# A change to a kernel

A Trainium2 kernel in raw Bass. Each change is traced through the code before it is run; then its result is given, and at the end why.

## The inputs

From the reference program:

~~~python
kernel_name = 'mk_seq_postln_d1_jaxref_r8_00c926'
~~~

The reference program's inputs, by name, type and shape:

~~~text
L0_attn_src: float32 [4, 1024, 128]
L0_attn_ln1_g: float32 [128]
L0_attn_ln1_b: float32 [128]
L0_attn_ln2_g: float32 [128]
L0_attn_ln2_b: float32 [128]
L0_attn_W1: float32 [128, 512]
L0_attn_b1: float32 [512]
L0_attn_W2: float32 [512, 128]
L0_attn_b2: float32 [128]
L0_ffn_w_q: float32 [128, 2048]
L0_ffn_bn_gamma: float32 [2048]
L0_ffn_bn_beta: float32 [2048]
L0_ffn_keys: float32 [8, 32, 2, 128]
L0_ffn_down_embed: float32 [1024, 128]
L0_ffn_up_embed: float32 [1024, 128]
~~~

## The kernel

This version passes the check below. Parts that the changes do not touch are left out, as marked.

~~~python
import itertools
from contextlib import ExitStack
import concourse.bass as bass
from concourse import mybir
ALU = mybir.AluOpType
ACT = mybir.ActivationFunctionType
AX_X = mybir.AxisListType.X
F32 = mybir.dt.float32
BF16 = mybir.dt.bfloat16
F16 = mybir.dt.float16
P = 128
HEADS = 16
DH = 8
W = 32
WIN = 3 * W
GROUPS = 4
BLOCKS = P // W
VW = DH + 1
FF = 512
FC = FF // P
PK_HEADS = 8
KEYS = 32
TOPK = 8
EXPERTS = KEYS * KEYS
EC = EXPERTS // P
PH = 2 * PK_HEADS
EPS = 1e-5
TERMS = 4
CANDS = 28
GROUP = KEYS // 4
QB = 3
Q_SPLIT = (slice(0, 3 * QB), slice(3 * QB, PH))
MASKED = -1e30
SLACK = 2.0 ** -21
TABLES = "natural_log_exp_and_others"
def attention_and_product_keys(nc, x, x_wrapped, xT_wrapped, ln1_g, ln1_b, ln2_g, ln2_b, w1, b1, w2, b2, w_q, w_qT,
                               gamma, beta, keysT, downT, up, out):
    tokens = x.shape[0]
    NT = tokens // P
    NQ = NT // 4
    PAIRS = NT // 2
    T = xT_wrapped.shape[1]
    ROWS = 100
    FIRST_ROW = 28
    KEY_COLS = 2 * P + 2 * W
    PART = HEADS * KEY_COLS
    CHUNKS = ((0, 2), (2, 4), (4, 8), (8, 12), (12, 16))
    COLS = [slice(2 * P * lo, 2 * P * (hi - 1) + KEY_COLS) for lo, hi in CHUNKS]
    WIDTH = [cols.stop - cols.start for cols in COLS]
    with ExitStack() as ctx:
        def sb(name, shape, dt=F32):
            return ctx.enter_context(nc.sbuf_tensor(name, shape, dt))
        def sem(name):
            return ctx.enter_context(nc.semaphore(name))
        def two(name, shape, dt=F32):
            return [sb(f"{name}{p}", shape, dt) for p in range(2)]
        def two_sems(name):
            return [sem(f"{name}{p}") for p in range(2)]
        ps = ctx.enter_context(nc.psum_tensor("ps", [P, 8, 512], F32))
        terms = nc.dram_tensor("terms", (PAIRS, 5 * DH, PART), BF16, kind="Internal").ap()
        ident = sb("ident", [P, P])
        ident_bf = sb("ident_bf", [P, P], BF16)
        ones = sb("ones", [P, P])
        zeros = sb("zeros", [P, P + 1], BF16)
        minus_half = sb("minus_half", [P, 16])
        fold4 = sb("fold4", [P, W])
        spread4 = sb("spread4", [W, P])
        band = sb("band", [W, WIN])
        mask = sb("mask", [P, 5 * BLOCKS * WIN], BF16)
        ln1_g_col = sb("ln1_g_col", [P, 1])
        ln1_b_col = sb("ln1_b_col", [P, 1])
        b2_col = sb("b2_col", [P, 1])
        out_bias = sb("out_bias", [P, 1])
        ln2_g_all = sb("ln2_g_all", [P, P])
        ln2_b_all = sb("ln2_b_all", [P, P])
        b1_col = sb("b1_col", [P, FC])
        w1_sb = sb("w1_sb", [P, FF])
        w2_sb = sb("w2_sb", [P, FC, P])
        wq_sb = sb("wq_sb", [P, PH * P])
        wqT_sb = sb("wqT_sb", [P, PH, P])
        keysT_sb = sb("keysT_sb", [P, PH, KEYS])
        gamma_sb = sb("gamma_sb", [P, PH])
        beta_sb = sb("beta_sb", [P, PH])
# ... lines 84 to 94 left out
        TILE_KEYS = P + 2 * W
# ... lines 96 to 106 left out
        SCORES = GROUPS * BLOCKS * WIN
        PADDED = GROUPS * BLOCKS * P
# ... lines 109 to 149 left out
        w_sim = tile_rows[:, 2048:2560]
        c_rows = sb("c_rows", [P, PH * KEYS], BF16)
        row_heads = sb("row_heads", [P, P], BF16)
        xT_tile = two("xT_tile", [P, P])
        top = two("top", [P, PH, TOPK])
        top_rel = sb("top_rel", [P, PH, TOPK])
        r3 = prod[:, 0:4, :]
        cand = sb("cand", [P, PK_HEADS, CANDS])
        best = two("best", [P, PK_HEADS, TOPK])
        best_exp = two("best_exp", [P, PK_HEADS, TOPK])
        z = sb("z", [P, PK_HEADS])
        rz = two("rz", [P, PK_HEADS])
        limits = two("limits", [P, PK_HEADS, 10])
        rel_exp = [tile_rows[:, 2560 + 512 * p:3072 + 512 * p].rearrange("p (a k h) -> p a k h", a=2, h=PK_HEADS) for p in range(2)]
        def halves(flat):
            return [flat[:, p * EXPERTS:(p + 1) * EXPERTS] for p in range(2)]
        left = [v.rearrange("p (i h l) -> p i h l", i=KEYS, h=PK_HEADS) for v in halves(wqT_sb[:].rearrange("p a d -> p (a d)"))]
        right = [v.rearrange("p (j h l) -> p j h l", j=KEYS, h=PK_HEADS) for v in halves(wq_sb[:])]
        leftT = [v.rearrange("p (r i s) -> p r s i", i=KEYS, s=2) for v in halves(hidT[:].rearrange("p c i -> p (c i)"))]
        rightT_flat = halves(r1_x1[:].rearrange("p a b c -> p (a b c)"))
        rightT = [v.rearrange("p (r j s) -> p r s j", j=KEYS, s=2) for v in rightT_flat]
        blocks_of = [arena[:, p * 4 * EXPERTS:(p + 1) * 4 * EXPERTS].rearrange("p (q r j s) -> p q r s j", q=4, j=KEYS, s=2)
                     for p in range(2)]
        blocks_flat = [arena[:, p * 4 * EXPERTS:(p + 1) * 4 * EXPERTS].rearrange("p (q x) -> p q x", q=4) for p in range(2)]
# ... lines 174 to 223 left out
        bias_summed = sem("bias_summed")
        x1T_b2_done = sem("x1T_b2_done")
        x1T_done = sem("x1T_done")
        x1T_copied = sem("x1T_copied")
        ff1_done = sem("ff1_done")
        relu_done = sem("relu_done")
        ff2_done = sem("ff2_done")
        x3_done = sem("x3_done")
        x3_kept = sem("x3_kept")
        x3T_done = sem("x3T_done")
        x3T_copied = sem("x3T_copied")
        gram_done = sem("gram_done")
        r2_normed = sem("r2_normed")
        r2_scaled = sem("r2_scaled")
        r3_done = sem("r3_done")
        moment_ready = sem("moment_ready")
        z_banks = sem("z_banks")
        prod_done = sem("prod_done")
        q_step = sem("q_step")
        q_var_done = sem("q_var_done")
        q_rstd_done = sem("q_rstd_done")
        keys_ready = sem("keys_ready")
        c_row_done = sem("c_row_done")
        w_sim_done = sem("w_sim_done")
        c_step = sem("c_step")
        w_sim_copied = sem("w_sim_copied")
        blocks_zeroed = sem("blocks_zeroed")
        xT_in = two_sems("xT_in")
        down_done = sem("down_done")
        gelu_done = sem("gelu_done")
        sim_done = sem("sim_done")
        top_done = sem("top_done")
        rel_done = sem("rel_done")
        relexp_done = sem("relexp_done")
        top_step = sem("top_step")
        cand_ready = sem("cand_ready")
        best_done = sem("best_done")
        bestexp_done = sem("bestexp_done")
        z_done = sem("z_done")
        rz_done = sem("rz_done")
        theta_done = sem("theta_done")
        limits_done = sem("limits_done")
        edges_done = sem("edges_done")
        masked = sem("masked")
        scaled = sem("scaled")
        right_ready = sem("right_ready")
        classes_done = sem("classes_done")
        left_ready = sem("left_ready")
        rightT_done = sem("rightT_done")
        leftT_done = sem("leftT_done")
        blocks_in = two_sems("blocks_in")
        outer_done = sem("outer_done")
        gated_done = sem("gated_done")
        up_done = sem("up_done")
        eps_ready = sem("eps_ready")
        limits_set = sem("limits_set")
        d_mean = sem("d_mean")
        d_square = sem("d_square")
        d_var = sem("d_var")
        d_rstd = sem("d_rstd")
        d_shift = sem("d_shift")
        out_ready = sem("out_ready")
        stored = two_sems("stored")
        N_WEIGHTS = 8
        N_LATE = 7
        block = ctx.enter_context(nc.Block())
        def need(eng, s, n):
            if not isinstance(n, int) or n > 0:
                eng.wait_ge(s, n)
        def hold(eng):
            eng.sem_inc(seq, 1)
        def over_pairs(eng, n, body):
            body(0, True, False)
            with eng.Fori(1, n - 1) as i:
                body(i, False, False)
            body(n - 1, False, True)
        def bcast(ap, dim, n):
            wide = ap.unsqueeze(dim)
            return wide.broadcast_to([n if d == dim else size for d, size in enumerate(wide.shape)])
        def stretch(ap, n):
            return ap.broadcast_to(list(ap.shape[:-1]) + [n])
        def have(t):
            return not isinstance(t, int) or 0 <= t < NT
        def over_tiles(eng, body):
            for i in (-1, 0, 1):
                body(i)
            with eng.Fori(2, PAIRS - 2) as i:
                body(i)
            for i in (PAIRS - 2, PAIRS - 1, PAIRS):
                body(i)
        def tok(t, n=P):
            return bass.ds(t * P, n)
        @block.sync
        def _(sp):
# ... lines 318 to 329 left out
            def keep_terms(c):
                sp.wait_ge(x_split, c + 1)
                for i in range(*CHUNKS[c]):
                    src = x_terms[c][:, :, 2 * P * (i - CHUNKS[c][0]):2 * P * (i - CHUNKS[c][0]) + KEY_COLS]
                    for at, n in ((0, 3), (3, 2)):
                        dst = terms[i, DH * at:DH * (at + n)].rearrange("(a c) (h t) -> (c h) a t", a=n, t=KEY_COLS)
                        sp.dma_start(dst, src[:, 0:n]).then_inc(terms_out[c], 16)
            def rows(i):
                u = i % 2
                for flat, step in ((q_flat[u], 0), (k_flat[u], DH)):
                    at = terms[i, 0:1]
                    sp.dma_start(flat[FIRST_ROW:ROWS], bass.AP(at.tensor, at.offset, [[PART, 3 * DH], [step * PART, 3],
                                                                                      [1, PART]])
                                 ).then_inc(rows_in[u], 16)
            def x_load(j, u, n=4):
                need(sp, mid_ready, 2 * (j - 1))
                at = x_wrapped[bass.ds(2 * j * P, P), :]
                sp.dma_start(x_pair[u][:, 0:n], bass.AP(at.tensor, at.offset, [[P, P], [2 * W * P, n], [1, P]])
                             ).then_inc(x_in[u], 16)
# ... lines 349 to 374 left out
            def b2_loads(i, first, last):
                for q in range(2):
                    n = 2 * i + q
                    need(sp, xlnb_ready, n - 1)
                    sp.dma_start(x4[q][:], x[bass.ds(n * 512, 512), :].rearrange("(a p) d -> p a d", p=P)
                                 ).then_inc(x4_in[q], 16)
                if first:
                    for dst, src in weights:
                        sp.dma_start(dst, src).then_inc(late_in, 16)
# ... lines 384 to 386 left out
            def x_columns(t, p):
                need(sp, sim_done, t - 1)
                hold(sp)
                sp.dma_start(xT_tile[p][:], xT[:, tok(t)]).then_inc(xT_in[p], 16)
            def fill_blocks(t, p):
                sp.wait_ge(rightT_done, t + 1)
                hold(sp)
                need(sp, outer_done, 2 * (t - 1))
                hold(sp)
                for q in range(4):
                    rows = slice(32 * q, 32 * q + 32)
                    sp.dma_start(blocks_flat[p][rows, q], rightT_flat[p][rows]).then_inc(blocks_in[p], 16)
            def store(t, p):
                sp.wait_ge(out_ready, t + 1)
                hold(sp)
                sp.dma_start(out[tok(t), :], out_tile[p][:]).then_inc(stored[p], 16)
            x_columns(0, 0)
            def d_dma(i):
                for p in range(2):
                    t, o = 2 * i + p, 1 - p
                    if have(t + 3):
                        x_columns(t + 3, o)
                    if have(t - 3):
                        store(t - 3, o)
                    if have(t):
                        fill_blocks(t, p)
            over_tiles(sp, d_dma)
# ... lines 414 to 417 left out
        def _(pool):
# ... lines 419 to 422 left out
            for q in range(2):
                nc.gpsimd.memset(v_mid[q][:], 1.0)
                nc.gpsimd.memset(v_edge[q][:], 1.0)
                nc.gpsimd.memset(x3[q][:], 1.0)
                nc.gpsimd.memset(limits[q][:], 0.0)
            nc.gpsimd.memset(band[:], 0.0)
            nc.gpsimd.memset(ident[:], 0.0).then_inc(ident_ready, 1)
            pool.wait_ge(ident_ready, 1)
            nc.gpsimd.affine_select(out=ident[:], in_=ident[:], compare_op=ALU.not_equal, fill=1.0, base=0,
                                    pattern=[[-1, P]], channel_multiplier=1).then_inc(ident_ready, 1)
            nc.gpsimd.affine_select(out=band[:], in_=band[:], compare_op=ALU.is_ge, fill=MASKED, base=0,
                                    pattern=[[1, WIN]], channel_multiplier=-1).then_inc(band_ready, 1)
            pool.wait_ge(band_ready, 1)
            nc.gpsimd.affine_select(out=band[:], in_=band[:], compare_op=ALU.is_ge, fill=MASKED, base=2 * W,
                                    pattern=[[-1, WIN]], channel_multiplier=1).then_inc(band_ready, 1)
            for flat in (early, xT, hid_flat, prod_flat):
# ... lines 439 to 443 left out
            def heads_of(flat):
                return flat.rearrange("p (h d) -> p h d", d=DH)
            def edge_values(t, j, k):
                p, u = k % 2, (k // 2) % 2
                if p == 0:
                    pool.wait_ge(x_in[u], 16 * (j + 1 + k // 4))
                need(pool, pv_done, GROUPS * (t - 1))
                hold(pool)
                nc.gpsimd.tensor_copy(v_edge[p][:, :, 0:DH], heads_of(x_pair[u][:, 2 * p])).then_inc(edge_ready, 1)
            def mid_values(t, k):
                p, u = k % 2, (k // 2) % 2
                pool.wait_ge(edge_ready, t + 1)
                need(pool, r1_done, t - 1)
                hold(pool)
                nc.gpsimd.tensor_copy(v_mid[p][:, :, 0:DH], heads_of(x_pair[u][:, 2 * p + 1])).then_inc(mid_ready, 1)
            def copy_rows(t, j, k):
                p, u = k % 2, k // 2
                if p == 0:
                    pool.wait_ge(rows_in[u], 32 * (j + 1))
                need(pool, scores_done, GROUPS * (t - 1))
                hold(pool)
                at = p * (P // 2)
                nc.gpsimd.tensor_copy(q_words[p], q_pairs[u][:, :, at + W // 2:at + W // 2 + P // 2]).then_inc(rows_ready, 1)
                nc.gpsimd.tensor_copy(k_words[p], k_pairs[u][:, :, at:at + TILE_KEYS // 2]).then_inc(rows_ready, 1)
            def b1_operands(j, first, last):
                for k in range(4):
                    t = 4 * j + k
                    edge_values(t + 1, j, k + 1)
                    if not (last and k > 0):
                        copy_rows(t + 3, j + (k + 3) // 4, (k + 3) % 4)
                    if not (last and k == 3):
                        mid_values(t + 1, k + 1)
# ... lines 476 to 482 left out
            def rsqrt(k, lo, hi):
                pool.wait_ge(var_done, k + 1)
                hold(pool)
                nc.gpsimd.tensor_tensor(rstd[:, 4 * lo:4 * hi], var_eps[:, 4 * lo:4 * hi], minus_half[:, 4 * lo:4 * hi],
                                        ALU.pow).then_inc(rstd_done, 1)
            def ln3_shifts(n, k):
                pool.wait_ge(rstd_done, k + 1)
                hold(pool)
                nc.gpsimd.tensor_tensor(ln3_shift[:], minus_mean[:], rstd[:, 8:12], ALU.mult).then_inc(shift3_ready, 1)
            def x_and_bias(n, i, q):
                pool.wait_ge(x4_in[q], 16 * (i + 1))
                need(pool, r3_done, n - 1)
                hold(pool)
                nc.gpsimd.tensor_tensor(x_lnb[q][:], x4[q][:], bcast(ln2_b_all[:], 1, 4), ALU.add
                                        ).then_inc(xlnb_ready, 1)
            rsqrt(0, 1, 3)
            x_and_bias(0, 0, 0)
            pool.wait_ge(pv_done, GROUPS * NT)
            def b2_pool(i, first, last):
                for q in range(2):
# ... lines 503 to 509 left out
                    nc.gpsimd.tensor_copy(arena[:, bass.ds(n * EXPERTS, EXPERTS)].rearrange("p (a d) -> p a d", d=P),
                                          bcast(zeros[:, 0:P], 1, EC)).then_inc(blocks_zeroed, 1)
            over_pairs(pool, NQ // 2, b2_pool)
            rsqrt(2 * NQ + 1, 2, 3)
            ln3_shifts(NQ - 1, 2 * NQ + 1)
            for part, ks in enumerate(Q_SPLIT):
                pool.wait_ge(q_var_done, part + 1)
                hold(pool)
                nc.gpsimd.tensor_tensor(q_rstd[:, ks], q_var[:, ks], minus_half[:, ks], ALU.pow).then_inc(q_rstd_done, 1)
            def tops(t, p):
                pool.wait_ge(top_done, t + 1)
                need(pool, limits_set, t)
                hold(pool)
                nc.gpsimd.tensor_tensor(top_rel[:], top[p][:], stretch(top[p][:, :, 0:1], TOPK), ALU.subtract
                                        ).then_inc(top_step, 1)
                pool.wait_ge(top_step, t + 1)
                need(pool, best_done, t)
                hold(pool)
                xs, ys = top_rel[:, 0:PK_HEADS, :], top_rel[:, PK_HEADS:PH, :]
                nc.gpsimd.tensor_tensor(cand[:, :, 0:16].rearrange("p h (a b) -> p h a b", a=2),
                                        bcast(xs[:, :, 0:2], 3, TOPK), bcast(ys, 2, 2), ALU.add)
                nc.gpsimd.tensor_tensor(cand[:, :, 16:CANDS].rearrange("p h (a b) -> p h a b", b=2),
                                        bcast(xs[:, :, 2:TOPK], 3, 2), bcast(ys[:, :, 0:2], 2, TOPK - 2), ALU.add
                                        ).then_inc(cand_ready, 1)
            def thresholds(t, p):
                pool.wait_ge(best_done, t + 1)
                pool.wait_ge(limits_set, t + 1)
                hold(pool)
                theta = limits[p][:, :, 6:7]
                nc.gpsimd.tensor_scalar(theta, best[p][:, :, TOPK - 1:TOPK], 1.0 + SLACK, -SLACK, ALU.mult, ALU.add
                                        ).then_inc(theta_done, 1)
                pool.wait_ge(theta_done, t + 1)
                hold(pool)
                nc.gpsimd.tensor_tensor(limits[p][:, :, 5:9:3], stretch(theta, 2), limits[p][:, :, 2:5:2], ALU.subtract
                                        ).then_inc(limits_done, 1)
            def scale_exps(t, p):
                pool.wait_ge(rz_done, t + 1)
                pool.wait_ge(relexp_done, t + 1)
                hold(pool)
                ey = rel_exp[p][:, 1]
                nc.gpsimd.tensor_tensor(ey, ey, bcast(rz[p][:], 1, KEYS), ALU.mult).then_inc(scaled, 1)
            def scale_right(t, p):
                pool.wait_ge(scaled, t + 1)
                pool.wait_ge(masked, 2 * t + 1)
                hold(pool)
                nc.gpsimd.tensor_tensor(right[p], right[p], bcast(rel_exp[p][:, 1], 3, TERMS), ALU.mult
                                        ).then_inc(right_ready, 1)
            def classes(t, p):
                pool.wait_ge(masked, 2 * t + 2)
                hold(pool)
                nc.gpsimd.tensor_tensor(left[p][:, :, :, 0:TERMS - 1], left[p][:, :, :, 0:TERMS - 1],
                                        left[p][:, :, :, 1:TERMS], ALU.subtract).then_inc(classes_done, 1)
            def scale_left(t, p):
                pool.wait_ge(classes_done, t + 1)
                hold(pool)
                ex = rel_exp[p][:, 0]
                nc.gpsimd.tensor_tensor(left[p][:, :, :, 0:TERMS - 1], left[p][:, :, :, 0:TERMS - 1],
                                        bcast(ex, 3, TERMS - 1), ALU.mult).then_inc(left_ready, 1)
            def last_power(t):
                pool.wait_ge(d_var, t + 1)
                need(pool, out_ready, t)
                hold(pool)
                nc.gpsimd.tensor_tensor(rstd4[:], var4[:], minus_half[:, 0:1], ALU.pow).then_inc(d_rstd, 1)
            def d_pool(i):
                for p in range(2):
                    t, o = 2 * i + p, 1 - p
                    if have(t):
                        scale_exps(t, p)
                    if have(t - 3):
                        last_power(t - 3)
                    if have(t):
                        scale_right(t, p)
                    if have(t + 1):
                        tops(t + 1, o)
                    if have(t):
                        classes(t, p)
                    if have(t + 1):
                        thresholds(t + 1, o)
                    if have(t):
                        scale_left(t, p)
            over_tiles(pool, d_pool)
            last_power(NT - 1)
        @block.tensor
        def _(pe):
            pe.wait_ge(ident_ready, 2)
            pe.wait_ge(consts_ready, 3)
            pe.wait_ge(band_ready, 2)
            nc.tensor.matmul(ps[:, 2, 0:WIN], spread4[:], band[:], start=True, stop=True).then_inc(band_spread, 1)
            pe.wait_ge(mask_ready, 3)
            def scores(t, i, p, half):
                groups = (2 * half, 2 * half + 1)
                mask_at = bass.ds((i % 4 + p) * (BLOCKS * WIN), BLOCKS * WIN)
                if half == 0:
                    pe.wait_ge(rows_ready, 2 * (t + 1))
# ... lines 604 to 612 left out
                def edges_of(columns):
                    return columns.rearrange("p (b s c) -> p b s c", s=3, c=W)[:, :, 0:3:2]
# ... lines 615 to 642 left out
            def attn_out(t, p, copied):
                pe.wait_ge(norm_done, 2 * t + 2)
                pe.wait_ge(pt_copied, copied)
                for h in range(4):
                    for b in range(BLOCKS):
                        place = ps[32 * b:32 * b + 32, 4, 0:P].rearrange("p (g h d) -> p h g d", g=GROUPS, h=4)
                        mm = nc.tensor.matmul(place[:, h], ident[:, 32 * h:32 * h + 32], heads_out[p][:, :, b, :],
                                              start=True, stop=True)
                mm.then_inc(attn_done, 1)
# ... lines 652 to 669 left out
            def y1_transpose(n, q):
                pe.wait_ge(y1_done, n + 1)
                need(pe, x1T_b2_done, n)
                for a in range(4):
                    mm = nc.tensor.transpose(ps[:, 0, a * P:(a + 1) * P], y1[q][:, a, :], ident[:])
                mm.then_inc(x1T_done, 1)
            def hidden_products(n):
                pe.wait_ge(x1T_copied, n + 1)
                for c in range(FC):
                    need(pe, relu_done, FC * n + c - 1)
                    nc.tensor.matmul(ps[:, 1 + c % 2, :], w1_sb[:, c * P:(c + 1) * P], x1T[:], start=True, stop=True
                                     ).then_inc(ff1_done, 1)
# ... lines 682 to 702 left out
            def gram_products(n, q):
                pe.wait_ge(x3_done, n + 1)
                for a in range(4):
                    mm = nc.tensor.matmul(ps[:, 5, 0:P + 1], x3[q][:, a, 0:P], x3[q][:, a, :], start=False, stop=True,
                                          skip_group_check=True)
                mm.then_inc(gram_done, 1)
            def x3_transpose(n, q):
                need(pe, x3T_copied, n)
                for a in range(4):
                    mm = nc.tensor.transpose(ps[:, 4, a * P:(a + 1) * P], x3[q][:, a, 0:P], ident[:])
                mm.then_inc(x3T_done, 1)
            def b2_pe(i, first, last):
                for q in range(2):
                    n = 2 * i + q
                    more = not (last and q == 1)
                    if more:
                        y1_transpose(n + 1, 1 - q)
                    if not first:
                        gram_products(n - 2, q)
                    if more:
                        hidden_products(n + 1)
                    if not first:
                        x3_transpose(n - 2, q)
                    if more:
                        output_products(n + 1, 1 - q)
            over_pairs(pe, NQ // 2, b2_pe)
            for q in range(2):
                gram_products(NQ - 2 + q, q)
                x3_transpose(NQ - 2 + q, q)
            pe.wait_ge(late_in, 16 * N_LATE)
            pe.wait_ge(moment_ready, 1)
            for k in range(PH):
                if k == 4 * QB:
                    pe.wait_ge(x3T_copied, NQ)
                mm = nc.tensor.matmul(ps[:, k // QB, (k % QB) * (P + 1):(k % QB + 1) * (P + 1)],
                                      wq_sb[:, k * P:(k + 1) * P], second_moment[:], start=True, stop=True)
                if k % QB == QB - 1 or k == PH - 1:
                    mm.then_inc(z_banks, 1)
            for part, ks in enumerate(Q_SPLIT):
                pe.wait_ge(keys_ready, part + 1)
                nc.tensor.matmul(ps[:, 7 * part, ks.start * KEYS:ks.stop * KEYS], ones[:],
                                 keys_shifted[:, ks].rearrange("p a k -> p (a k)"), start=True, stop=True
                                 ).then_inc(c_row_done, 1)
                for k in range(ks.start, ks.stop):
                    for g in range(4):
                        mm = nc.tensor.matmul(ps[32 * g:32 * g + 32, 6, k * KEYS:(k + 1) * KEYS],
                                              wqT_sb[:, k, 32 * g:32 * g + 32], keys_scaled[:, k, :],
                                              start=True, stop=True)
            mm.then_inc(w_sim_done, 1)
            pe.wait_ge(c_step, 10)
            pe.wait_ge(w_sim_copied, 1)
            def similarities(t, p, i):
                pe.wait_ge(xT_in[p], 16 * (i + 1))
                need(pe, masked, 2 * (t - 1))
                nc.tensor.matmul(ps[:, p, :], xT_tile[p][:], w_sim, start=True, stop=False, skip_group_check=True)
                nc.tensor.matmul(ps[:, p, :], row_heads[:], c_rows[:], start=False, stop=True, skip_group_check=True
                                 ).then_inc(sim_done, 1)
            def outer(t, p, i):
                pe.wait_ge(leftT_done, t + 1)
                pe.wait_ge(blocks_in[p], 64 * (i + 1))
                for half in range(2):
                    need(pe, gated_done, 2 * (t - 1) + half + 1)
                    slots = ps[:, 2 + half, :].rearrange("p (j k q c s) -> p k c q j s", j=EC // 2, k=4, q=4, s=2)
                    for k in range(4):
                        for c in range(4):
                            r = 4 * (4 * half + k) + c
                            for g in range(4):
                                mm = nc.tensor.matmul(slots[32 * g:32 * g + 32, k, c], leftT[p][:, r // 2, r % 2, :],
                                                      blocks_of[p][:, :, r // 2, r % 2, GROUP * g:GROUP * (g + 1)],
                                                      start=True, stop=True)
                    mm.then_inc(outer_done, 1)
            def down(t):
                for half in range(2):
                    need(pe, gelu_done, 2 * (t - 1) + half + 1)
                    for c in range(4 * half, 4 * half + 4):
                        mm = nc.tensor.matmul(ps[:, 4 + half, (c % 4) * P:(c % 4 + 1) * P],
                                              downT_sb[:, c * P:(c + 1) * P],
                                              xT[:, tok(t)].rearrange("p (q r k) -> p r q k", q=4, k=4),
                                              start=True, stop=True)
                    mm.then_inc(down_done, 1)
            def up_projection(t, p):
                need(pe, out_ready, t - 1)
                nc.tensor.matmul(ps[:, 6 + p, 0:P], ident[:], kept[:, tok(t)], start=True, stop=False)
                pe.wait_ge(gated_done, 2 * t + 2)
                pairs = gated[p].rearrange("p (c k z) -> p c z k", c=EC // 2, z=2)
                for c in range(EC):
                    mm = nc.tensor.matmul(ps[:, 6 + p, 0:P], pairs[:, c // 2, c % 2], up_sb[:, c, :], start=False,
                                          stop=(c == EC - 1))
                mm.then_inc(up_done, 1)
            def d_pe(i):
                for p in range(2):
                    t, o = 2 * i + p, 1 - p
                    if have(t + 2):
                        similarities(t + 2, p, i + 1)
                    if have(t - 1):
                        up_projection(t - 1, o)
                    if have(t + 1):
                        down(t + 1)
                    if have(t):
                        outer(t, p, i)
            over_tiles(pe, d_pe)
        @block.scalar
        def _(a):
            def copy(out_ap, in_ap):
                return nc.scalar.activation(out_ap, in_ap, ACT.Copy)
# ... lines 808 to 812 left out
            def exps(t, p):
                for half in range(2):
                    a.wait_ge(shift_done, 2 * t + half + 1)
                    need(a, pt_done, GROUPS * (t - 2) + 2 * half + 2)
                    s = slice(4 * half, 4 * half + 4)
                    nc.scalar.activation(windows[p][:, s, :], shifted[p][:, s, :], ACT.Exp).then_inc(exp_done, 1)
            def probs_copy(t):
                for g in range(GROUPS):
                    a.wait_ge(pt_done, GROUPS * t + g + 1)
                    need(a, pv_done, GROUPS * (t - 1) + g + 1)
                    copy(probsT[g][:].rearrange("p b i -> p (b i)"), ps[:, 4 + g % 2, :]).then_inc(pt_copied, 1)
            def stage(n, q):
                a.wait_ge(r1_done, 4 * n + 4)
                need(a, y1_done, n - 1)
                copy(r1[q].rearrange("p a d -> p (a d)"), kept[:, bass.ds(n * 512, 512)]).then_inc(r1_staged, 1)
            a.wait_ge(probs_cleared, 2)
            exps(0, 0)
            def b1_act(i, first, last):
                if last:
                    stage(0, 0)
                    stage(1, 1)
                for p in range(2):
                    probs_copy(2 * i + p)
                    if not (last and p == 1):
                        exps(2 * i + p + 1, 1 - p)
            over_pairs(a, PAIRS, b1_act)
            a.wait_ge(weights_in, 16 * N_WEIGHTS)
            def hidden(n):
                a.wait_ge(x1T_done, n + 1)
                need(a, ff1_done, FC * n)
                nc.scalar.activation(x1T[:], ps[:, 0, :], ACT.Identity, bias=ln1_b_col[:], scale=ln1_g_col[:]
                                     ).then_inc(x1T_copied, 1)
                nc.scalar.activation(x1T_b2[:], ps[:, 0, :], ACT.Identity, bias=out_bias[:], scale=ln1_g_col[:]
                                     ).then_inc(x1T_b2_done, 1)
                need(a, ff2_done, n)
                for c in range(FC):
                    a.wait_ge(ff1_done, FC * n + c + 1)
                    nc.scalar.activation(hidT[:, c, :], ps[:, 1 + c % 2, :], ACT.Relu, bias=b1_col[:, c:c + 1]
                                         ).then_inc(relu_done, 1)
            def normalise3(n, q):
# ... lines 853 to 856 left out
                for s in range(4):
                    last = nc.scalar.activation(x3[q][:, s, 0:P], r3[:, s, :], ACT.Identity, bias=ln3_shift[:, s:s + 1],
                                                scale=rstd[:, 8 + s:9 + s])
                last.then_inc(x3_done, 1)
                a.wait_ge(x3_done, n + 1)
                copy(kept[:, bass.ds(n * 512, 512)].rearrange("p (a d) -> p a d", a=4), x3[q][:, :, 0:P]
                     ).then_inc(x3_kept, 1)
            def x3T_copy(n):
                a.wait_ge(x3T_done, n + 1)
                for k in range(4):
                    last = copy(xT[:, bass.ds(n * 512 + k * P, P)].rearrange("p (q r c) -> p r q c", q=4, c=4),
                                ps[:, 4, k * P:(k + 1) * P].rearrange("p (r q c) -> p r q c", q=4, c=4))
                last.then_inc(x3T_copied, 1)
            a.wait_ge(bias_summed, 1)
            hidden(0)
            def b2_act(i, first, last):
                for q in range(2):
                    n = 2 * i + q
                    if not last:
                        stage(n + 2, q)
                    if not (last and q == 1):
                        hidden(n + 1)
                    if not first:
                        x3T_copy(n - 2)
                    if not (first and q == 0):
                        normalise3(n - 1, 1 - q)
            over_pairs(a, NQ // 2, b2_act)
            x3T_copy(NQ - 2)
            normalise3(NQ - 1, 1)
            x3T_copy(NQ - 1)
            def gelus(t, p):
                need(a, gated_done, 2 * (t - 1))
                for half in range(2):
                    a.wait_ge(down_done, 2 * t + half + 1)
                    nc.scalar.activation(
                        act[p][:, half * 512:(half + 1) * 512].rearrange("p (j k s) -> p j s k", j=2, s=2),
                        ps[:, 4 + half, :].rearrange("p (j s k) -> p j s k", j=2, s=2), ACT.Gelu_apprx_tanh
                    ).then_inc(gelu_done, 1)
            def best_exps(t, p):
                a.wait_ge(best_done, t + 1)
                nc.scalar.activation(best_exp[p][:], best[p][:], ACT.Exp).then_inc(bestexp_done, 1)
            def rel_exps(t, p):
                a.wait_ge(rel_done, t + 1)
                need(a, left_ready, t - 1)
                nc.scalar.activation(rel_exp[p].rearrange("p a k h -> p a h k"),
                                     ps[:, p, :].rearrange("p (a h k) -> p a h k", a=2, h=PK_HEADS), ACT.Exp
                                     ).then_inc(relexp_done, 1)
            def set_limits(t, p):
                a.wait_ge(top_step, t + 1)
                need(a, masked, 2 * (t - 1))
                copy(limits[p][:, :, 2:5:2].rearrange("p h a -> p a h"), top_rel[:, :, 1].rearrange("p (a h) -> p a h", a=2))
                copy(limits[p][:, :, 7:10:2], stretch(top_rel[:, 0:PK_HEADS, 1:2], 2)).then_inc(limits_set, 1)
            def last_mean(t, p):
                a.wait_ge(up_done, t + 1)
                nc.scalar.activation(scratch[:], ps[:, 6 + p, 0:P], ACT.Copy, scale=-1.0 / P, accum_out=minus_mean4[:]
                                     ).then_inc(d_mean, 1)
            def last_square(t, p):
                a.wait_ge(d_mean, t + 1)
                nc.scalar.activation(scratch[:], ps[:, 6 + p, 0:P], ACT.Square, bias=minus_mean4[:], accum_out=square4[:]
                                     ).then_inc(d_square, 1)
            def last_variance(t):
                a.wait_ge(d_square, t + 1)
                nc.scalar.activation(var4[:], square4[:], ACT.Identity, bias=eps_col[:], scale=1.0 / P).then_inc(d_var, 1)
            def last_norm(t, p, i):
                a.wait_ge(d_rstd, t + 1)
                nc.scalar.activation(shift4[:], minus_mean4[:], ACT.Copy, scale=rstd4[:]).then_inc(d_shift, 1)
                a.wait_ge(d_shift, t + 1)
                need(a, stored[p], 16 * i)
                nc.scalar.activation(out_tile[p][:], ps[:, 6 + p, 0:P], ACT.Identity, bias=shift4[:], scale=rstd4[:]
                                     ).then_inc(out_ready, 1)
            a.wait_ge(eps_ready, 1)
            a.wait_ge(w_sim_done, 1)
            copy(w_sim, ps[:, 6, :]).then_inc(w_sim_copied, 1)
            a.preload_act_table_set(TABLES)
            def d_act(i):
                for p in range(2):
                    t, o = 2 * i + p, 1 - p
                    if have(t + 1):
                        rel_exps(t + 1, o)
                        set_limits(t + 1, o)
                    if have(t - 2):
                        last_mean(t - 2, p)
                    if have(t + 1):
                        best_exps(t + 1, o)
                    if have(t - 2):
                        last_square(t - 2, p)
                        last_variance(t - 2)
                        last_norm(t - 2, p, i - 1)
                    if have(t + 1):
                        gelus(t + 1, o)
                        a.preload_act_table_set(TABLES)
            over_tiles(a, d_act)
        @block.vector
        def _(v):
            V = nc.vector
            v.wait_ge(ident_ready, 2)
            V.tensor_reduce(fold4[:], ident[:].rearrange("p (q c) -> p c q", q=4), AX_X, ALU.add).then_inc(consts_ready, 1)
            V.tensor_copy(spread4[:].rearrange("p (q c) -> p q c", q=4), bcast(ident[0:W, 0:W], 1, 4)
                          ).then_inc(consts_ready, 1)
            V.tensor_copy(ident_bf[:], ident[:]).then_inc(consts_ready, 1)
            v.wait_ge(consts_ready, 3)
            V.tensor_copy(row_heads[:], stretch(fold4[:, 0:1], P))
            def split_x(c):
                v.wait_ge(x_high, c + 1)
                V.tensor_tensor(x_f32[c], x_f32[c], x_terms[c][:, 0], ALU.subtract).then_inc(x_rest, 1)
                v.wait_ge(x_mid, c + 1)
                V.tensor_tensor(x_terms[c][:, 2], x_f32[c], x_terms[c][:, 1], ALU.subtract).then_inc(x_split, 1)
            split_x(0)
            v.wait_ge(band_spread, 1)
            m = mask[:].rearrange("p (b c) -> p b c", c=WIN)
            V.tensor_copy(m, bcast(ps[:, 2, 0:WIN], 1, 5 * BLOCKS)).then_inc(mask_ready, 1)
            v.wait_ge(mask_ready, 1)
            V.memset(m[:, 0, 0:W], MASKED).then_inc(mask_ready, 1)
            V.memset(m[:, 5 * BLOCKS - 1, 2 * W:WIN], MASKED).then_inc(mask_ready, 1)
            def shift(t, p, half):
                at = 8 * half
                sc = ps[:, 2 * half:2 * half + 2, 0:BLOCKS * WIN].rearrange("p a (b c) -> p a b c", c=WIN)
                mx = row_max[p][:, at:at + 8]
                v.wait_ge(scores_done, GROUPS * t + 2 * half + 2)
                V.tensor_reduce(mx.rearrange("p (a b) -> p a b", a=2), sc, AX_X, ALU.max).then_inc(max_done, 1)
                v.wait_ge(max_done, 2 * t + half + 1)
                need(v, exp_done, 2 * (t - 2) + half + 1)
                V.tensor_tensor(shifted[p][:, at // 2:at // 2 + 4, :].rearrange("p (a u) (w c) -> p a (u w) c", a=2, w=2), sc,
                                bcast(mx.rearrange("p (a b) -> p a b", a=2), 3, WIN), ALU.subtract
                                ).then_inc(shift_done, 1)
            def normalise(t, p, half):
                pv = ps[:, 6 + half, 0:8 * VW].rearrange("p (k c) -> p k c", c=VW)
                n = 2 * t + half
                v.wait_ge(pv_done, GROUPS * t + 2 * half + 2)
                V.reciprocal(rdenom[half][:], pv[:, :, DH]).then_inc(norm_step, 1)
                v.wait_ge(norm_step, n + 1)
                if half == 0:
                    need(v, attn_done, t - 1)
                V.tensor_tensor(heads_out[p][:, 2 * half:2 * half + 2].rearrange("p g b d -> p (g b) d"), pv[:, :, 0:DH],
                                bcast(rdenom[half][:], 2, DH), ALU.mult).then_inc(norm_done, 1)
            def residual(t, p):
                v.wait_ge(attn_done, t + 1)
                v.wait_ge(mid_ready, t + 1)
                V.tensor_tensor(kept[:, tok(t)].rearrange("p (h d) -> p h d", d=DH),
                                ps[:, 4, 0:P].rearrange("p (h d) -> p h d", d=DH), v_mid[p][:, :, 0:DH], ALU.add
                                ).then_inc(r1_done, 1)
# ... lines 998 to 1001 left out
            def ln_stats(norm, src):
                for a in range(4):
                    last = V.bn_stats(stats[:, 4 * norm + a, :], src[:, a, :])
                return last
# ... lines 1006 to 1017 left out
            def ln_apply(norm, src, dst, done):
                for a in range(4):
                    j = 4 * norm + a
                    last = V.tensor_scalar(dst[:, a, :], src[:, a, :], moments[:, j, 0:1], rstd[:, j:j + 1],
                                           ALU.subtract, ALU.mult)
                last.then_inc(done, 1)
            def ln1_stats(n, q, place=1):
                v.wait_ge(r1_staged, n + 1)
                return ln_stats(place, r1[q])
            def ln1_apply(n, q, place=1):
                need(v, x1T_done, n - 1)
                ln_apply(place, r1[q], y1[q], y1_done)
            def ln2_stats(n, q):
                v.wait_ge(ff2_done, n + 1)
                return ln_stats(0, ps[:, 3 + 3 * q, :].rearrange("p (a d) -> p a d", a=4))
            def ln2_apply(n, q):
                ln_apply(0, ps[:, 3 + 3 * q, :].rearrange("p (a d) -> p a d", a=4), r2, r2_normed)
                v.wait_ge(r2_normed, n + 1)
                V.tensor_tensor(r2, r2, bcast(ln2_g_all[:], 1, 4), ALU.mult).then_inc(r2_scaled, 1)
                v.wait_ge(r2_scaled, n + 1)
                v.wait_ge(xlnb_ready, n + 1)
                need(v, x3_done, n)
                V.tensor_tensor(r3, r2, x_lnb[q][:], ALU.add).then_inc(r3_done, 1)
            def ln3_stats(n):
                v.wait_ge(r3_done, n + 1)
                return ln_stats(2, r3)
# ... lines 1044 to 1088 left out
            def q_moments(b):
                n = min(QB, PH - QB * b)
                v.wait_ge(z_banks, b + 1)
                z3 = ps[:, b, 0:n * (P + 1)].rearrange("p (k c) -> p k c", c=P + 1)
                V.tensor_copy(q_mean[:, QB * b:QB * b + n], z3[:, :, P])
                V.tensor_tensor(prod[:, QB * b:QB * b + n, :], z3[:, :, 0:P], wqT_sb[:, QB * b:QB * b + n, :], ALU.mult
                                ).then_inc(prod_done, 1)
            def q_sums(b):
                n = min(QB, PH - QB * b)
                v.wait_ge(prod_done, b + 1)
                return V.tensor_reduce(q_var[:, QB * b:QB * b + n], prod[:, QB * b:QB * b + n, :], AX_X, ALU.add)
            def q_variance(part):
                ks = Q_SPLIT[part]
                V.tensor_tensor(q_mean2[:, ks], q_mean[:, ks], q_mean[:, ks], ALU.mult).then_inc(q_step, 1)
                v.wait_ge(q_step, 3 * part + 2)
                V.tensor_tensor(q_var[:, ks], q_var[:, ks], q_mean2[:, ks], ALU.subtract).then_inc(q_step, 1)
                v.wait_ge(q_step, 3 * part + 3)
                V.tensor_scalar(q_var[:, ks], q_var[:, ks], 0.0, EPS, ALU.max, ALU.add).then_inc(q_var_done, 1)
            def scale_keys(part):
# ... lines 1108 to 1113 left out
                V.tensor_tensor(q_shift[:, ks], beta_sb[:, ks], q_shift[:, ks], ALU.subtract).then_inc(q_step, 1)
                V.tensor_tensor(keys_scaled[:, ks], keysT_sb[:, ks], bcast(q_scale[:, ks], 2, KEYS), ALU.mult)
                v.wait_ge(q_step, 6 + 3 * part + 3)
                V.tensor_tensor(keys_shifted[:, ks], keysT_sb[:, ks], bcast(q_shift[:, ks], 2, KEYS), ALU.mult
                                ).then_inc(keys_ready, 1)
            for b in range(6):
# ... lines 1120 to 1125 left out
            def split_constants(part):
                cols = slice(Q_SPLIT[part].start * KEYS, Q_SPLIT[part].stop * KEYS)
                c_rest = rel_exp[0].rearrange("p a k h -> p (a k h)")
                v.wait_ge(c_row_done, part + 1)
                V.tensor_copy(c_rows[:, cols], ps[:, 7 * part, cols]).then_inc(c_step, 1)
                v.wait_ge(c_step, 5 * part + 1)
                V.tensor_tensor(c_rest[:, cols], ps[:, 7 * part, cols], c_rows[:, cols], ALU.subtract).then_inc(c_step, 1)
                v.wait_ge(c_step, 5 * part + 2)
                V.tensor_copy(c_rows[2 * W:3 * W, cols], c_rest[2 * W:3 * W, cols]).then_inc(c_step, 1)
                V.tensor_copy(c_rows[W:2 * W, cols], c_rest[W:2 * W, cols])
                V.memset(c_rows[3 * W:P, cols], 0.0)
                v.wait_ge(c_step, 5 * part + 3)
                V.tensor_tensor(c_rest[2 * W:3 * W, cols], c_rest[2 * W:3 * W, cols], c_rows[2 * W:3 * W, cols],
                                ALU.subtract).then_inc(c_step, 1)
                v.wait_ge(c_step, 5 * part + 4)
                V.tensor_copy(c_rows[2 * W:3 * W, cols], c_rest[2 * W:3 * W, cols]).then_inc(c_step, 1)
            for part in range(2):
                scale_keys(part)
            for part in range(2):
                split_constants(part)
            def top_keys(t, p):
                v.wait_ge(sim_done, t + 1)
                need(v, cand_ready, t - 1)
                hold(v)
                for k in range(PH):
                    last = V.max(top[p][:, k, :], ps[:, p, k * KEYS:(k + 1) * KEYS])
                last.then_inc(top_done, 1)
                v.wait_ge(top_done, t + 1)
                sims = ps[:, p, :].rearrange("p (a k) -> p a k", a=PH)
                V.tensor_tensor(sims, sims, stretch(top[p][:, :, 0:1], KEYS), ALU.subtract).then_inc(rel_done, 1)
            def top_pairs(t, p):
                v.wait_ge(cand_ready, t + 1)
                hold(v)
                for h in range(PK_HEADS):
                    last = V.max(best[p][:, h, :], cand[:, h, :])
                last.then_inc(best_done, 1)
            def edges(t, p):
                v.wait_ge(limits_done, t + 1)
                V.tensor_reduce(limits[p][:, :, 0:2], limits[p][:, :, 6:10].rearrange("p h (a e) -> p h a e", e=2), AX_X,
                                ALU.min).then_inc(edges_done, 1)
            def normaliser(t, p):
                v.wait_ge(bestexp_done, t + 1)
                V.tensor_reduce(z[:], best_exp[p][:], AX_X, ALU.add).then_inc(z_done, 1)
                v.wait_ge(z_done, t + 1)
                need(v, scaled, t - 1)
                V.reciprocal(rz[p][:], z[:]).then_inc(rz_done, 1)
            def masks(t, p):
                sims = ps[:, p, :].rearrange("p (a h k) -> p a k h", a=2, h=PK_HEADS)
                v.wait_ge(relexp_done, t + 1)
                V.tensor_tensor(right[p], bcast(sims[:, 1], 3, TERMS), bcast(limits[p][:, :, 3:7], 1, KEYS), ALU.is_ge
                                ).then_inc(masked, 1)
                v.wait_ge(edges_done, t + 1)
                V.tensor_tensor(left[p], bcast(sims[:, 0], 3, TERMS), bcast(limits[p][:, :, 0:4], 1, KEYS), ALU.is_ge
                                ).then_inc(masked, 1)
            def turn_right(t, p, i):
                v.wait_ge(right_ready, t + 1)
                need(v, blocks_in[p], 64 * i)
                V.transpose(rightT[p].rearrange("p r s j -> p j r s"), right[p].rearrange("p j h l -> p j (h l)")
                            ).then_inc(rightT_done, 1)
            def turn_left(t, p):
                v.wait_ge(left_ready, t + 1)
                need(v, outer_done, 2 * (t - 1))
                V.transpose(leftT[p].rearrange("p r s i -> p i r s"), left[p].rearrange("p i h l -> p i (h l)")
                            ).then_inc(leftT_done, 1)
            def gate(t, p):
                v.wait_ge(gelu_done, 2 * t + 2)
                need(v, up_done, t - 1)
                out4, act4 = (b.rearrange("p (j a x) -> p j a x", j=EC // 2, a=2) for b in (gated[p], act[p]))
                for half in range(2):
                    v.wait_ge(outer_done, 2 * t + half + 1)
                    V.tensor_tensor(out4[:, :, half], ps[:, 2 + half, :].rearrange("p (j x) -> p j x", j=EC // 2),
                                    act4[:, :, half], ALU.mult).then_inc(gated_done, 1)
            v.wait_ge(x3_kept, NQ)
            def d_dve(i):
                for p in range(2):
                    t, o = 2 * i + p, 1 - p
                    if have(t + 1):
                        top_keys(t + 1, o)
                    if have(t):
                        turn_right(t, p, i)
                    if have(t + 1):
                        top_pairs(t + 1, o)
                    if have(t - 1):
                        gate(t - 1, o)
                    if have(t + 1):
                        edges(t + 1, o)
                        normaliser(t + 1, o)
                        masks(t + 1, o)
                    if have(t):
                        turn_left(t, p)
            over_tiles(v, d_dve)
_OUT = ((4, 1024, 128), "float32")
def kernel(**inputs):
    import numpy as np
    import concourse.bacc as bacc
    from concourse.bass_utils import run_bass_kernel_spmd
    a = {k: np.asarray(v) for k, v in inputs.items()}
    x = a["L0_attn_src"].reshape(4096, 128)
    arrays = {
        "x": x,
        "x_wrapped": np.concatenate([x[-2 * W:], x, x[:2 * W]]),
        "xT_wrapped": np.concatenate([x[-W:], x, x[:W]]).reshape(-1, HEADS, DH).transpose(2, 1, 0).reshape(P, -1),
        "ln1_g": a["L0_attn_ln1_g"], "ln1_b": a["L0_attn_ln1_b"],
        "ln2_g": a["L0_attn_ln2_g"], "ln2_b": a["L0_attn_ln2_b"],
        "w1": a["L0_attn_W1"], "b1": a["L0_attn_b1"].reshape(FC, P).T,
        "w2": a["L0_attn_W2"], "b2": a["L0_attn_b2"],
        "w_q": a["L0_ffn_w_q"], "w_qT": a["L0_ffn_w_q"].reshape(P, PH, P).transpose(2, 1, 0),
        "gamma": a["L0_ffn_bn_gamma"].reshape(PH, P).T, "beta": a["L0_ffn_bn_beta"].reshape(PH, P).T,
        "keysT": a["L0_ffn_keys"].transpose(3, 2, 0, 1).reshape(P, PH, KEYS),
        "downT": a["L0_ffn_down_embed"].reshape(KEYS, 4, GROUP, P).transpose(3, 2, 1, 0).reshape(P, EXPERTS),
        "up": a["L0_ffn_up_embed"].reshape(KEYS, 4, GROUP, P).transpose(1, 0, 2, 3).reshape(P, EC, P),
    }
    arrays = {f"in_{k}": np.ascontiguousarray(v) for k, v in arrays.items()}
    nc = bacc.Bacc("TRN2", target_bir_lowering=False, num_devices=1)
    args = [nc.dram_tensor(k, v.shape, mybir.dt.from_np(v.dtype), kind="ExternalInput").ap() for k, v in arrays.items()]
    out = nc.dram_tensor("out", (4096, 128), F32, kind="ExternalOutput").ap()
    attention_and_product_keys(nc, *args, out)
    r = run_bass_kernel_spmd(nc, [arrays], core_ids=[0])
    return r.results[0]["out"].reshape(_OUT[0])
~~~

## The check

Each version is built for the chip and then run in the instruction-level simulator with its race detector on. The run must end, and the outputs must be finite and agree with the reference within bounds. A version can fail by a data race, a semaphore race, a deadlock, NaN or inf, wrong values, a read of memory that it has not written, or a refusal by the build. The simulator fills memory that was never written with NaN and refuses most reads of bytes that still belong to an earlier tile. The race detector takes semaphore waits and drains, with what follows from them, as order. Queue order serves between TensorE's matmuls and transposes, except in the row-tile case below; on another engine it does not order a compute instruction's write after an earlier compute instruction's read, whatever the distance. It also counts as data races, when nothing orders them, two engines on one PSUM bank and 32-partition quadrant, reads included; two matmuls from different row tiles of one tiling mode into one bank and quadrant; and two Pool instructions in which different Q7 cores both read or both write the same 16 partitions, the cores being counted from each operand's start partition. A wait on an engine's compute instruction covers its earlier compute instructions. Most reads of SBUF or PSUM bytes last written under another tensor's name are refused, padding included.

## Change 1, to the kernel above

~~~diff
--- before.py
+++ after.py
@@ -32,6 +32,7 @@
 Q_SPLIT = (slice(0, 3 * QB), slice(3 * QB, PH))
 MASKED = -1e30
 SLACK = 2.0 ** -21
+STEEP = 2.0 ** 110
 TABLES = "natural_log_exp_and_others"
 def attention_and_product_keys(nc, x, x_wrapped, xT_wrapped, ln1_g, ln1_b, ln2_g, ln2_b, w1, b1, w2, b2, w_q, w_qT,
                                gamma, beta, keysT, downT, up, out):
@@ -265,6 +266,7 @@
         limits_done = sem("limits_done")
         edges_done = sem("edges_done")
         masked = sem("masked")
+        firsts_done = sem("firsts_done")
         scaled = sem("scaled")
         right_ready = sem("right_ready")
         classes_done = sem("classes_done")
@@ -556,6 +558,7 @@
                                         ).then_inc(right_ready, 1)
             def classes(t, p):
                 pool.wait_ge(masked, 2 * t + 2)
+                pool.wait_ge(firsts_done, t + 1)
                 hold(pool)
                 nc.gpsimd.tensor_tensor(left[p][:, :, :, 0:TERMS - 1], left[p][:, :, :, 0:TERMS - 1],
                                         left[p][:, :, :, 1:TERMS], ALU.subtract).then_inc(classes_done, 1)
@@ -906,6 +909,11 @@
                 need(a, masked, 2 * (t - 1))
                 copy(limits[p][:, :, 2:5:2].rearrange("p h a -> p a h"), top_rel[:, :, 1].rearrange("p (a h) -> p a h", a=2))
                 copy(limits[p][:, :, 7:10:2], stretch(top_rel[:, 0:PK_HEADS, 1:2], 2)).then_inc(limits_set, 1)
+            def first_keys(t, p):
+                need(a, leftT_done, t - 1)
+                nc.scalar.activation(left[p][:, :, :, TERMS - 1].rearrange("p i h -> p h i"),
+                                     ps[:, p, 0:PK_HEADS * KEYS].rearrange("p (h k) -> p h k", h=PK_HEADS), ACT.Relu,
+                                     bias=1.0, scale=STEEP).then_inc(firsts_done, 1)
             def last_mean(t, p):
                 a.wait_ge(up_done, t + 1)
                 nc.scalar.activation(scratch[:], ps[:, 6 + p, 0:P], ACT.Copy, scale=-1.0 / P, accum_out=minus_mean4[:]
@@ -932,8 +940,9 @@
                 for p in range(2):
                     t, o = 2 * i + p, 1 - p
                     if have(t + 1):
+                        set_limits(t + 1, o)
                         rel_exps(t + 1, o)
-                        set_limits(t + 1, o)
+                        first_keys(t + 1, o)
                     if have(t - 2):
                         last_mean(t - 2, p)
                     if have(t + 1):
@@ -1171,11 +1180,13 @@
                 V.reciprocal(rz[p][:], z[:]).then_inc(rz_done, 1)
             def masks(t, p):
                 sims = ps[:, p, :].rearrange("p (a h k) -> p a k h", a=2, h=PK_HEADS)
-                v.wait_ge(relexp_done, t + 1)
+                v.wait_ge(firsts_done, t + 1)
                 V.tensor_tensor(right[p], bcast(sims[:, 1], 3, TERMS), bcast(limits[p][:, :, 3:7], 1, KEYS), ALU.is_ge
                                 ).then_inc(masked, 1)
+                normaliser(t, p)
                 v.wait_ge(edges_done, t + 1)
-                V.tensor_tensor(left[p], bcast(sims[:, 0], 3, TERMS), bcast(limits[p][:, :, 0:4], 1, KEYS), ALU.is_ge
+                V.tensor_tensor(left[p][:, :, :, 0:TERMS - 1], bcast(sims[:, 0], 3, TERMS - 1),
+                                bcast(limits[p][:, :, 0:TERMS - 1], 1, KEYS), ALU.is_ge
                                 ).then_inc(masked, 1)
             def turn_right(t, p, i):
                 v.wait_ge(right_ready, t + 1)
@@ -1209,7 +1220,6 @@
                         gate(t - 1, o)
                     if have(t + 1):
                         edges(t + 1, o)
-                        normaliser(t + 1, o)
                         masks(t + 1, o)
                     if have(t):
                         turn_left(t, p)
~~~

### Trace

1. The hunks, in order.
- `STEEP = 2.0 ** 110`: a new constant.
- `firsts_done`: a new semaphore.
- `classes` (Pool) gains `wait_ge(firsts_done, t + 1)`.
- New `first_keys` (ScalarE): reads `ps[:, p, 0:256]`, writes `left[p][:, :, :, 3]`, waits on `leftT_done`, increments `firsts_done`.
- `d_act`: the order becomes `set_limits`, `rel_exps`, `first_keys`.
- `masks` (VectorE): waits on `firsts_done` in place of `relexp_done`, calls `normaliser` between its two compares, and its second compare covers terms 0..2 only.
- `d_dve`: the separate `normaliser` call goes.

2. Left out: the declarations of `tile_rows`, `arena`, `gated`, `act`, `seq`, and parts of b2_dve, b2_pool, scale_keys and load_weights; they are not guessed at.

3. PSUM bank p (0 or 1), new ScalarE read. Is it ordered with the other engines?
- VectorE writes the bank in `top_keys(t)` and increments `rel_done`. `rel_exps(t)`, directly in front of `first_keys(t)` on ScalarE, has `a.wait_ge(rel_done, t + 1)`, which holds the sequencer for both.
- VectorE reads the bank in `masks(t)` after `firsts_done >= t + 1`. A wait on that instruction covers the earlier `rel_exps(t)` too, so the dropped `relexp_done` wait is replaced.
- TensorE overwrites the bank in `similarities(t + 2)` after `masked >= 2 * (t + 1)`, both compares of tile t, which follow `firsts_done`. For tile 0: `similarities(2)` needs `masked >= 2`. No two engines meet on the bank.

4. The write to `left[p]` slot 3. Who read those bytes before? `left` views `wqT_sb`; NT = 32.
- Tiles 0 and 1: `need(a, leftT_done, t - 1)` is skipped (-1, 0). Among the earlier readers of `wqT_sb` are the TensorE `w_sim` matmuls, covered by `a.wait_ge(w_sim_done, 1)`, and `q_moments` on VectorE, which precedes `top_keys(0)` and so is covered by `rel_done`.
- Tile 2: needs `leftT_done >= 1`, that is `turn_left(0)`, same parity. Tile 17 needs 16, `turn_left(15)`; tile 31 needs 30, `turn_left(29)`. Correct each time.
- `classes(t - 2)` reads slots 1..3 on Pool. `scale_left(t - 2)` waits `classes_done`, `turn_left(t - 2)` waits `left_ready`, so `leftT_done` covers it.
- The readers of the new write: `classes(t)` waits `firsts_done >= t + 1`; `turn_left(t)` follows through `left_ready`. VectorE writes slots 0..2, disjoint bytes, and after `firsts_done` anyway.

5. Values. The old slot 3 was `sims >= limits[..., 3]`. Writers of `limits`: `edges` 0:2, `set_limits` 2, 4, 7, 9, `thresholds` 6, 5, 8. Index 3 keeps the memset 0.0, so the old value is 1 exactly at the top key (relative similarity 0), else 0. The new value is Relu(x · 2^110 + 1): 1 at x = 0; for x < -2^-110 it is 0. Differences of fp32 similarities of ordinary size are far larger than 2^-110, and |x| would need 2^18 to overflow. Layout: bank columns are (a h k), half a = 0 is columns 0..255 as `p h k`; the output is rearranged `p h i`, shape [128, 8, 32] on both sides. The values match. ScalarE may read PSUM and write SBUF in fp32. Relu is in every table set, by the Trainium skill "ScalarE: Activation LUTs", so no set changes. That page allows immediates for scale and bias; whether the builder accepts `bias=1.0` is not decided by printed lines.

6. Deadlock by the new order? ScalarE per step, with s = t + 1: `set_limits(s)`, `rel_exps(s)`, `first_keys(s)`, `last_mean`, `best_exps(s)`, ..., `gelus(s)`. VectorE: `top_keys(s)`, `turn_right(s-1)`, `top_pairs(s)`, `gate(s-2)`, `edges(s)`, `masks(s)`, `turn_left(s-1)`.
- `set_limits(s)` needs `top_step >= s + 1` from Pool `tops(s)`, which needs `top_done`, `limits_set >= s` (previous step) and, in front of it, `scale_exps(s-1)`, `last_power(s-4)`, `scale_right(s-1)`. These need `rz_done >= s`, `masked >= 2s - 1`, `d_var >= s - 3`, all from the previous step of VectorE and ScalarE.
- `first_keys(s)` needs `turn_left(s-2)`, the end of VectorE's previous step. That needs `scale_left(s-2)`, after `thresholds(s-1)`, which needs `limits_set >= s`: earlier on ScalarE.
- `masks(s)` needs `first_keys(s)`, then `normaliser(s)` needs `best_exps(s)`, which needs `top_pairs(s)`, earlier on VectorE. `last_mean(s-3)` in front needs `up_done`, from `gate(s-3)`, a step earlier.
- First trip, i = -1, p = 1, s = 0: `top_keys(0)`, `tops(0)`, `set_limits(0)`, `rel_exps(0)`, `first_keys(0)`, `top_pairs(0)`, `thresholds(0)`, `edges(0)`, `masks(0)` run in turn. No cycle appears; the last tile 31 has the same chain.

7. `normaliser` moved behind the first compare. Its own waits go with it. `z` is overwritten by tile t's reduce; the earlier read is `reciprocal(t-1)`, on VectorE, where queue order does not count. A covering chain: `rz_done(t-1)` → Pool `scale_exps(t-1)` → `scale_right(t-1)` → `right_ready >= t`, awaited by `turn_right(t-1)` before `masks(t)`. For `rz[p]`, `need(v, scaled, t - 1)` stays. `best_exp[p]` is rewritten by `best_exps(t+2)` after `best_done`, from a later VectorE instruction, which covers the reduce.

8. Did the old place of `normaliser` order something for the compares? In the old code it ran before both. The first compare writes `right[p]` and reads `limits[3:7]`.
- `limits` 4, 5, 6: `edges(t)` in front waits `limits_done >= t + 1`, after `thresholds`, which waited `limits_set`.
- `right[p]` was last read by `turn_right(t-2)` on VectorE. `top_keys(t)`, later in the queue, increments `top_done`, and VectorE itself waits `top_done >= t + 1`, covering it.
- The second compare writes `left[p]` slots 0..2, last read by `turn_left(t-2)`; that too precedes `top_keys(t)`. It reads `limits[0:3]` after `edges_done`.

9. `set_limits` ahead of `rel_exps`: what did it inherit from `rel_done` and `left_ready`? It writes `limits[p]` 2, 4, 7, 9. Readers from tile t-2: the compares, covered by `need(a, masked, 2 * (t - 1))`; `edges(t-2)`, earlier on VectorE than those compares; `thresholds(t-2)` on Pool, earlier than `top_step(t)`. It reads `top_rel` after `top_step`, and `tops(t+1)` waits `limits_set >= t + 1` before overwriting. `rel_exps` keeps both of its waits; `scale_exps` still waits `relexp_done`.

10. Semaphores. `firsts_done` has one incrementer, ScalarE, 32 times, awaited at t + 1. `masked` still rises twice a tile: 2t+1 for right, 2t+2 for left. Every count maps to one instruction.

11. Weighing. No race, cycle or value change follows from the printed lines. The riskiest new access is ScalarE's read of `ps[:, p]` beside VectorE's compare, closed by `v.wait_ge(firsts_done, t + 1)`; next is the write of slot 3, closed by `need(a, leftT_done, t - 1)`. The remaining doubt is the builder's handling of the immediate bias. The version should pass.

Verdict before the run: it passes the check (chance of passing: 82 in 100).

### Result

The version passed the check. It also gave the right result on a Trainium2 chip.

## Why change 1 passed

A near version failed with a data race:

~~~text
PsumBankConflict: PSUM bank conflict (core 0): DVE READ(ps) and the earlier Activation READ(ps) both use PSUM bank 0, partitions 0-31, and nothing orders them: the earlier instruction is Activation instruction #336 and engine DVE is only synchronized with Activation instructions through #335.
Prior Instruction I-4876 : ACT Activation out=[dt.float32@wqT_sb_set+3:[[2048, 128], [4, 8], [32, 32]]] in=[dt.float32@ps_set:[[4096, 128], [1, 256]], 1, 1298074214633707000000000000000000, 0] func=ActivationFunctionType.Relu  update:S[firsts_done]++1
[cut]
~~~

From that version to this one:

~~~diff
--- before.py
+++ after.py
@@ -758,5 +758,4 @@
                 pe.wait_ge(xT_in[p], 16 * (i + 1))
                 need(pe, masked, 2 * (t - 1))
-                need(pe, firsts_done, t - 1)
                 nc.tensor.matmul(ps[:, p, :], xT_tile[p][:], w_sim, start=True, stop=False, skip_group_check=True)
                 nc.tensor.matmul(ps[:, p, :], row_heads[:], c_rows[:], start=False, stop=True, skip_group_check=True
@@ -942,6 +941,7 @@
                     t, o = 2 * i + p, 1 - p
                     if have(t + 1):
+                        set_limits(t + 1, o)
                         rel_exps(t + 1, o)
-                        set_limits(t + 1, o)
+                        first_keys(t + 1, o)
                     if have(t - 2):
                         last_mean(t - 2, p)
@@ -951,7 +951,4 @@
                         last_square(t - 2, p)
                         last_variance(t - 2)
-                    if have(t + 1):
-                        first_keys(t + 1, o)
-                    if have(t - 2):
                         last_norm(t - 2, p, i - 1)
                     if have(t + 1):
@@ -1184,7 +1181,8 @@
             def masks(t, p):
                 sims = ps[:, p, :].rearrange("p (a h k) -> p a k h", a=2, h=PK_HEADS)
-                v.wait_ge(relexp_done, t + 1)
+                v.wait_ge(firsts_done, t + 1)
                 V.tensor_tensor(right[p], bcast(sims[:, 1], 3, TERMS), bcast(limits[p][:, :, 3:7], 1, KEYS), ALU.is_ge
                                 ).then_inc(masked, 1)
+                normaliser(t, p)
                 v.wait_ge(edges_done, t + 1)
                 V.tensor_tensor(left[p][:, :, :, 0:TERMS - 1], bcast(sims[:, 0], 3, TERMS - 1),
@@ -1223,5 +1221,4 @@
                     if have(t + 1):
                         edges(t + 1, o)
-                        normaliser(t + 1, o)
                         masks(t + 1, o)
                     if have(t):
~~~

The most fragile place is PSUM bank p. The new `first_keys` has ScalarE read `ps[:, p, 0:PK_HEADS * KEYS]`, and the compares in `masks` read the same bank on VectorE. The Trainium skill "PSUM — Partial Sum Buffer" decides the case: two engines on one bank and quadrant collide, read against read included, even on different columns.

`v.wait_ge(firsts_done, t + 1)` closes it. It also covers `rel_exps(t)`, which ScalarE issues earlier. TensorE's overwrite for tile t + 2 waits for `masked >= 2 * (t + 1)`, which follows both compares.

In the near version `masks` waited on `relexp_done`, and `first_keys` stood later in the ScalarE queue, behind `best_exps`, so no wait in front of the compares reached it. The message names that Relu: I-4876, output `wqT_sb_set+3` (slot 3 of `left[0]`), update `firsts_done`, bank 0. The VectorE read is cut off; it is likely the first compare of `masks(0)`. Instruction #335 is likely `best_exps(0)`, awaited through `bestexp_done`, directly in front of the Relu #336 on the first trip.

The skill page reports error status 1004 and wrong read data for this pairing on trn2. A chip run of the near version: not run.

The trace in hindsight. Step 3 decided it: it tied the new ScalarE read of bank p to `v.wait_ge(firsts_done, t + 1)`, the line whose absence made the near version fail, and step 11 ranked it the riskiest access. The counts of steps 3, 4, 6, 7 and 9 recount correctly. The result settles the doubt of steps 5 and 11: the builder accepts `bias=1.0` as an immediate. The chip result agrees with step 5's claim that the Relu reproduces the old slot 3. Step 4's list of earlier readers of `wqT_sb` rested on printed lines only, with the weight loads and parts of `scale_keys` left out; the pass shows no conflict there.

To carry over. When work moves to another engine and adds a read of a PSUM bank, check that every other engine's access to that bank, reads included, is ordered against the new instruction itself. A wait on an instruction issued earlier on that engine does not cover it.
